# A change to a kernel

A Trainium2 kernel in Tile for eight cores. Each change is traced through the code before it is run; then its result is given, and at the end why.

## The inputs

From the reference program:

~~~python
kernel_name = 'mk_seq_preln_d1_jaxref_r8_c82277'
_drawn_inputs = setup_float32
def setup_float32(seed: int=0):
    np.random.seed(seed)
    _w = jnp.asarray
    def _L0_attn_setup():
        import jax, jax.numpy as jnp
        import numpy as np
        D_ATT_IN = 128
        NUM_HEADS = 16
        D_Q = 64
        D_V = 64
        D_MODEL = 128
        def _trunc_normal(key, shape, std):
            return jax.random.truncated_normal(key, -3.0, 3.0, shape, dtype=jnp.float32) * std
        key = jax.random.key(0)
        k_x, k_q, k_k, k_v, k_o = jax.random.split(key, 5)
        def init_w(k, out_f, in_f):
            s = np.sqrt(2.0 / (in_f + out_f))
            return _trunc_normal(k, (out_f, in_f), s)
        return {'in_features': jax.random.normal(k_x, (4, 256, D_ATT_IN), dtype=jnp.float32), 'w_q': init_w(k_q, NUM_HEADS * D_Q, D_ATT_IN), 'w_k': init_w(k_k, NUM_HEADS * D_Q, D_ATT_IN), 'w_v': init_w(k_v, NUM_HEADS * D_V, D_ATT_IN), 'w_o': init_w(k_o, D_MODEL, NUM_HEADS * D_V)}
    _L0_attn_in = _L0_attn_setup()
    def _L0_ffn_setup():
        import jax, jax.numpy as jnp
        import numpy as np
        E, K, D, H = (8, 2, 128, 256)
        B, S = (1, 128)
        def _grouped_swiglu(x_sorted, counts, w1, w2, w3):
            if hasattr(jax.lax, 'ragged_dot'):
                gs = counts.astype(jnp.int32)
                h = jax.nn.silu(jax.lax.ragged_dot(x_sorted, w1, gs)) * jax.lax.ragged_dot(x_sorted, w3, gs)
                return jax.lax.ragged_dot(h, w2, gs)
            pos = jnp.arange(x_sorted.shape[0])
            eid = jnp.searchsorted(jnp.cumsum(counts), pos, side='right')
            out = jnp.zeros((x_sorted.shape[0], w2.shape[-1]), x_sorted.dtype)
            for e in range(w1.shape[0]):
                xm = jnp.where((eid == e)[:, None], x_sorted, 0.0)
                he = jax.nn.silu(xm @ w1[e]) * (xm @ w3[e])
                out = out + he @ w2[e]
            return out
        key = jax.random.key(0)
        k0, k1, k2, k3, k4 = jax.random.split(key, 5)
        sD = 1.0 / np.sqrt(D)
        sH = 1.0 / np.sqrt(H)
        return {'hidden_states': jax.random.normal(k0, (B, S, D), jnp.float32), 'gate_w': jax.random.normal(k1, (E, D), jnp.float32) * sD, 'w1': jax.random.normal(k2, (E, D, H), jnp.float32) * sD, 'w2': jax.random.normal(k3, (E, H, D), jnp.float32) * sH, 'w3': jax.random.normal(k4, (E, D, H), jnp.float32) * sD}
    _L0_ffn_in = _L0_ffn_setup()
    _d = {'L0_attn_in_features': _L0_attn_in['in_features'], 'L0_attn_w_q': _L0_attn_in['w_q'], 'L0_attn_w_k': _L0_attn_in['w_k'], 'L0_attn_w_v': _L0_attn_in['w_v'], 'L0_attn_w_o': _L0_attn_in['w_o'], 'L0_ffn_gate_w': _L0_ffn_in['gate_w'], 'L0_ffn_w1': _L0_ffn_in['w1'], 'L0_ffn_w2': _L0_ffn_in['w2'], 'L0_ffn_w3': _L0_ffn_in['w3']}
    _x0 = _d['L0_attn_in_features']
    _d['L0_attn_in_features'] = jax.random.normal(jax.random.fold_in(jax.random.key(0), 1), (4, 1024, 128), dtype=_x0.dtype)
    del _x0
    return _d
def setup_float32(seed=0):
    import zlib
    import numpy as np
    out = dict(_drawn_inputs(seed))
    spreads = {}
    factors = {}
    for name, (base, spread) in spreads.items():
        noise = np.random.default_rng([zlib.crc32(name.encode()), seed]).standard_normal(out[name].shape)
        drawn = base * np.exp(spread * noise) if base else spread * noise
        out[name] = jnp.asarray(drawn.astype(out[name].dtype))
    for name, factor in factors.items():
        out[name] = (out[name] * factor).astype(out[name].dtype)
    return out
def setup_inputs():
    return {k: jnp.asarray(v).astype(jnp.bfloat16) for k, v in setup_float32(0).items()}
~~~

## The kernel

This version passes the check below.

~~~python
from contextlib import ExitStack
import concourse.bass as bass
from concourse import mybir
F32 = mybir.dt.float32
BF16 = mybir.dt.bfloat16
AF = mybir.ActivationFunctionType
OP = mybir.AluOpType
AX = mybir.AxisListType
ET = mybir.EngineType
NEG = -1e30
def input_shard_spec():
    return {"L0_attn_in_features": (("core_a", "core_b"), None, None)}
def kernel(tc, ins, outs):
    nc = tc.nc
    x = ins["L0_attn_in_features"]
    wq, wk, wv, wo = (ins["L0_attn_w_" + c] for c in "qkvo")
    gw, w1, w2, w3 = (ins["L0_ffn_" + c] for c in ("gate_w", "w1", "w2", "w3"))
    out = outs[0]
    act = nc.scalar.activation
    mm = nc.tensor.matmul
    vec, pool = nc.vector, nc.gpsimd
    with ExitStack() as es:
        cp = es.enter_context(tc.sbuf_pool(name="const", bufs=1))
        wp = es.enter_context(tc.sbuf_pool(name="work", bufs=10))
        psM = es.enter_context(tc.psum_pool(name="psM", bufs=1))
        psO = es.enter_context(tc.psum_pool(name="psO", bufs=2))
        psE = es.enter_context(tc.psum_pool(name="psE", bufs=3))
        psS = es.enter_context(tc.psum_pool(name="psS", bufs=2))
        xall = cp.tile([128, 4, 2, 128], BF16, name="xall")
        xr = x[0].rearrange("(t p r) d -> p t r d", t=4, r=2)
        wqs = cp.tile([128, 8, 128], BF16, name="wqs")
        wks = cp.tile([128, 8, 128], BF16, name="wks")
        wvs = cp.tile([128, 8, 128], BF16, name="wvs")
        wos = cp.tile([128, 128, 8], BF16, name="wos")
        gws = cp.tile([128, 128], BF16, name="gws")
        w1s = cp.tile([128, 8, 128, 2], BF16, name="w1s")
        w3s = cp.tile([128, 8, 128, 2], BF16, name="w3s")
        w2s = cp.tile([128, 8, 2, 128], BF16, name="w2s")
        xq = cp.tile([128, 4, 128], BF16, name="xq")
        xn = cp.tile([128, 8, 128], BF16, name="xn")
        xnT = cp.tile([128, 8, 128], BF16, name="xnT")
        A = cp.tile([128, 128], BF16, name="A")
        B = cp.tile([128, 128], BF16, name="B")
        woT = cp.tile([128, 8, 128], BF16, name="woT")
        gwT = cp.tile([128, 8], BF16, name="gwT")
        QT = cp.tile([128, 4, 128], BF16, name="QT")
        V = cp.tile([128, 8, 132], BF16, name="V")
        eps = cp.tile([128, 1], F32, name="eps")
        mhalf = cp.tile([128, 2], F32, name="mhalf")
        zero = cp.tile([128, 512], BF16, name="zero")
        ident = cp.tile([128, 128], BF16, name="ident")
        maskS = cp.tile([128, 2, 128], BF16, name="maskS")
        maskT = cp.tile([128, 2, 128], BF16, name="maskT")
        x1 = cp.tile([128, 4, 128], F32, name="x1")
        xn2 = cp.tile([128, 4, 128], BF16, name="xn2")
        xn2T = cp.tile([128, 4, 128], BF16, name="xn2T")
        wr = cp.tile([128, 4, 8], BF16, name="wr")
        rsm = cp.tile([128, 4], F32, name="rsm")
        every = cp.tile([128, 4, 8, 128], BF16, name="every")
        def bank(pl, tag, shape, dt=F32):
            return pl.tile(shape, dt, name=tag)
        def dummy(n, ap):
            for _ in range(n):
                mm(ap, zero[:, 0:128], zero[:], start=True, stop=True, skip_group_check=True)
        nc.scalar.preload_act_table_set("natural_log_exp_and_others")
        nc.sync.dma_start(out=xall[:, 0:2], in_=xr[:, 0:2])
        nc.scalar.dma_start(out=xall[:, 2:4], in_=xr[:, 2:4])
        nc.sync.dma_start(out=wks[:], in_=wk.rearrange("(p c) i -> p c i", c=8))
        nc.scalar.dma_start(out=wqs[:], in_=wq.rearrange("(p c) i -> p c i", c=8))
        nc.sync.dma_start(out=wos[:], in_=wo.rearrange("m (p c) -> m p c", c=8))
        nc.sync.dma_start(out=wvs[:], in_=wv.rearrange("(p c) i -> p c i", c=8))
        vec.memset(zero[:], 0.0)
        vec.memset(eps[:], 1e-5)
        vec.memset(V[:, :, 128:129], 1.0)
        vec.memset(gws[:], 0.0)
        nc.sync.dma_start(out=gws[0:8, :], in_=gw[:, :])
        nc.sync.dma_start(out=w1s[:], in_=w1.rearrange("e d (p c) -> d e p c", c=2))
        nc.sync.dma_start(out=w3s[:], in_=w3.rearrange("e d (p c) -> d e p c", c=2))
        nc.sync.dma_start(out=w2s[:], in_=w2.rearrange("e (p c) d -> p e c d", c=2))
        group = [list(range(8))]
        cc = es.enter_context(tc.collective(replica_groups=group, shared_outs=[every[:]], sems=4))
        xblk = [xall[:, j // 2, j % 2] for j in range(8)]
        with tc.manual_schedule(engines={ET.PE, ET.Activation, ET.DVE, ET.Pool}):
            h_ac = nc.scalar.snap(nc.scalar.partition_id() % 2, min_val=0, max_val=1)
            pool.memset(ident[:], 0.0)
            pool.affine_select(
                out=ident[:], in_=ident[:], compare_op=OP.not_equal, fill=1.0, base=0, pattern=[[-1, 128]], channel_multiplier=1
            )
            h_pl = pool.snap(pool.partition_id() % 2, min_val=0, max_val=1)
            mwS = cp.tile([128, 129], BF16, name="mwS")
            mwT = cp.tile([128, 129], BF16, name="mwT")
            pool.memset(mwS[:], 0.0)
            pool.affine_select(
                out=mwS[:], in_=mwS[:], compare_op=OP.is_ge, fill=NEG, base=0, pattern=[[-1, 129]], channel_multiplier=1
            )
            pool.memset(mwT[:], 0.0)
            pool.affine_select(
                out=mwT[:], in_=mwT[:], compare_op=OP.is_ge, fill=NEG, base=-1, pattern=[[1, 129]], channel_multiplier=-1
            )
            pool.tensor_copy(maskS[:, 0], mwS[:, 0:128])
            pool.tensor_copy(maskS[:, 1], mwS[:, bass.ds(1 - h_pl, 128)])
            pool.tensor_copy(maskT[:, 0], mwT[:, 1:129])
            pool.tensor_copy(maskT[:, 1], mwT[:, bass.ds(h_pl, 128)])
            pool.memset(mhalf[:], -0.5)
            st1 = cp.tile([128, 8, 6], F32, name="st1")
            mv1 = cp.tile([128, 8, 2], F32, name="mv1")
            ls1 = cp.tile([128, 8], F32, name="ls1")
            rs1 = cp.tile([128, 8], F32, name="rs1")
            def stats(js):
                for j in js:
                    vec.bn_stats(out=st1[:, j], in_=xblk[j])
            def aggr(js):
                for j in js:
                    vec.bn_aggr(out=mv1[:, j], in_=st1[:, j])
            def rstd(hf):
                c = slice(4 * hf, 4 * hf + 4)
                act(ls1[:, c], mv1[:, c, 1], AF.Ln, bias=eps[:])
                act(rs1[:, c], ls1[:, c], AF.Exp, scale=-0.5)
            nm1 = cp.tile([128, 8], F32, name="nm1")
            def shift(hf):
                c = slice(4 * hf, 4 * hf + 4)
                vec.scalar_tensor_tensor(nm1[:, c], mv1[:, c, 0], -1.0, rs1[:, c], OP.mult, OP.mult)
            def norm(e, js):
                for j in js:
                    e.tensor_scalar(xn[:, j], xblk[j], rs1[:, j : j + 1], nm1[:, j : j + 1], OP.mult, OP.add)
            a_ps = bank(psO, "o", [128, 128])
            wt0 = bank(psO, "o", [128, 512])
            dummy(9, wt0[:])
            stats(range(0, 4))
            aggr(range(0, 4))
            rstd(0)
            stats(range(4, 7))
            shift(0)
            norm(pool, (3,))
            norm(vec, (0, 1))
            act(xn[:, 2], xblk[2], AF.Identity, scale=rs1[:, 2:3], bias=nm1[:, 2:3])
            stats((7,))
            aggr(range(4, 8))
            for c in range(8):
                mm(a_ps[:], wqs[:, c], wks[:, c], start=c == 0, stop=c == 7)
            act(A[:], a_ps[:], AF.Copy, scale=1.0 / 32.0)
            t0 = bank(psM, "m", [128, 4, 128], BF16)
            for j in (0, 1, 2, 3):
                nc.tensor.transpose(t0[:, j], xn[:, j], ident[:])
            vec.tensor_copy(xnT[:, 0:4], t0[:])
            rstd(1)
            q0 = bank(psE, "e", [128, 2, 2, 128])
            mm(q0[:].rearrange("d t r q -> d (t r q)"), A[:], xnT[:, 0:4], start=True, stop=True)
            def q_copy(hf, q):
                nc.scalar.copy(
                    QT[:, 2 * hf : 2 * hf + 2], q[:, :, bass.ds(h_ac, 1), :].rearrange("d t a q -> d t (a q)")
                )
            q_copy(0, q0)
            shift(1)
            norm(pool, (7,))
            norm(vec, (4, 5, 6))
            pool.tensor_copy(xq[:], xall[:, :, bass.ds(h_pl, 1), :].rearrange("p t a d -> p t (a d)"))
            def scores(t, b):
                nk = 2 * t + 2
                n = min(4, nk - b)
                last = b + n == nk
                s = bank(psS, "s", [128, 4, 128])
                mm(s[:, 0:n], QT[:, t], xnT[:, b : b + n], start=True, stop=not last)
                if last:
                    mm(s[:, n - 2 : n], ident[:], maskS[:], start=False, stop=True)
                return s
            mx = cp.tile([128, 4, 2], F32, name="mx")
            ngm = cp.tile([128, 4], BF16, name="ngm")
            def rowmax(t, b, s):
                n = min(4, 2 * t + 2 - b)
                dst = mx[:, t, b // 4 : b // 4 + 1] if t >= 2 else ngm[:, t : t + 1]
                vec.tensor_reduce(dst, s[:, 0:n].rearrange("q j k -> q (j k)"), AX.X, OP.max, negate=True)
                if b == 4:
                    vec.tensor_tensor(ngm[:, t : t + 1], mx[:, t, 0:1], mx[:, t, 1:2], OP.min)
            def scores_t(t, b):
                nk = 2 * t + 2
                n = min(4, nk - b)
                st = bank(psE, "e", [128, 4, 128])
                for j in range(n):
                    mm(st[:, j], xnT[:, b + j], QT[:, t], start=j == 0, stop=False, skip_group_check=True)
                if b + n == nk:
                    mm(st[:, n - 2 : n], ident[:], maskT[:], start=False, stop=False, skip_group_check=True)
                return st
            def sub_max(t, b, st):
                n = min(4, 2 * t + 2 - b)
                mm(
                    st[:, 0:n],
                    ngm[:, t : t + 1].to_broadcast([128, 128]),
                    ident[:].unsqueeze(1).to_broadcast([128, n, 128]),
                    start=False,
                    stop=True,
                    skip_group_check=True,
                )
            pts = [cp.tile([128, 2 * t + 2, 128], BF16, name="pt%d" % t) for t in range(4)]
            def probs(t, b, st):
                n = min(4, 2 * t + 2 - b)
                act(pts[t][:, b : b + n], st[:, 0:n], AF.Exp)
            def attend(t):
                nk = 2 * t + 2
                o = bank(psO, "o", [128, 129])
                for j in range(nk):
                    mm(o[:], pts[t][:, j], V[:, j, 0:129], start=j == 0, stop=j == nk - 1)
                return o
            rds = [cp.tile([128, 1], F32, name="rd%d" % t) for t in range(4)]
            def denom(t, o):
                vec.reciprocal(rds[t][:], o[:, 128:129])
            def residual(t, o):
                vec.scalar_tensor_tensor(x1[:, t], o[:, 0:128], rds[t][:], xq[:, t], OP.mult, OP.add)
            def values(j0):
                v = bank(psM, "m", [128, 4, 128])
                for j in range(4):
                    mm(v[:, j], xnT[:, j0 + j], B[:], start=j == 0, stop=j == 3, skip_group_check=True)
                nc.scalar.copy(V[:, j0 : j0 + 4, 0:128], v[:])
            wa_ps = bank(psM, "m", [128, 4, 128], BF16)
            for c in range(4):
                nc.tensor.transpose(wa_ps[:, c], wos[:, :, c], ident[:])
            wb_ps = bank(psO, "o", [128, 4, 128], BF16)
            for c in range(4):
                nc.tensor.transpose(wb_ps[:, c], wos[:, :, 4 + c], ident[:])
            s0 = scores(0, 0)
            vec.tensor_copy(woT[:, 0:4], wa_ps[:])
            nc.scalar.copy(woT[:, 4:8], wb_ps[:])
            t1 = bank(psO, "o", [128, 4, 128], BF16)
            for j in range(4):
                nc.tensor.transpose(t1[:, j], xn[:, 4 + j], ident[:])
            s1 = scores(1, 0)
            rowmax(0, 0, s0)
            vec.tensor_copy(xnT[:, 4:8], t1[:])
            rowmax(1, 0, s1)
            b_ps = bank(psO, "o", [128, 128])
            for c in range(8):
                mm(b_ps[:], wvs[:, c], woT[:, c], start=c == 0, stop=c == 7)
            nc.scalar.copy(B[:], b_ps[:])
            q1 = bank(psE, "e", [128, 2, 2, 128])
            mm(q1[:].rearrange("d t r q -> d (t r q)"), A[:], xnT[:, 4:8], start=True, stop=True)
            q_copy(1, q1)
            st0 = scores_t(0, 0)
            sub_max(0, 0, st0)
            probs(0, 0, st0)
            values(0)
            g_ps = bank(psO, "o", [128, 128], BF16)
            nc.tensor.transpose(g_ps[:], gws[:], ident[:])
            vec.tensor_copy(gwT[:], g_ps[:, 0:8])
            s2a = scores(2, 0)
            rowmax(2, 0, s2a)
            s2b = scores(2, 4)
            rowmax(2, 4, s2b)
            st1_ = scores_t(1, 0)
            o0 = attend(0)
            sub_max(1, 0, st1_)
            probs(1, 0, st1_)
            s3a = scores(3, 0)
            denom(0, o0)
            residual(0, o0)
            s3b = scores(3, 4)
            rowmax(3, 0, s3a)
            st2a = scores_t(2, 0)
            o1 = attend(1)
            denom(1, o1)
            residual(1, o1)
            st2b = scores_t(2, 4)
            sub_max(2, 0, st2a)
            sub_max(2, 4, st2b)
            probs(2, 0, st2a)
            probs(2, 4, st2b)
            st2 = cp.tile([128, 4, 6], F32, name="st2")
            mv2 = cp.tile([128, 4, 2], F32, name="mv2")
            rs2 = cp.tile([128, 4], F32, name="rs2")
            def ln2_stats(hf):
                for t in (2 * hf, 2 * hf + 1):
                    vec.bn_stats(out=st2[:, t], in_=x1[:, t])
                for t in (2 * hf, 2 * hf + 1):
                    vec.bn_aggr(out=mv2[:, t], in_=st2[:, t])
                c = slice(2 * hf, 2 * hf + 2)
                if hf == 0:
                    act(rs2[:, c], mv2[:, c, 1], AF.Ln, bias=eps[:])
                    act(rs2[:, c], rs2[:, c], AF.Exp, scale=-0.5)
                else:
                    pool.tensor_scalar(rs2[:, c], mv2[:, c, 1], 1e-5, None, OP.add)
                    pool.tensor_tensor(rs2[:, c], rs2[:, c], mhalf[:], OP.pow)
            def ln2_apply(hf):
                for e, t in ((vec, 2 * hf), (vec, 2 * hf + 1)):
                    e.tensor_scalar(xn2[:, t], x1[:, t], mv2[:, t, 0:1], rs2[:, t : t + 1], OP.subtract, OP.mult)
            def ln2_turn(hf):
                tt = bank(psM, "m", [128, 2, 128], BF16)
                for u in range(2):
                    nc.tensor.transpose(tt[:, u], xn2[:, 2 * hf + u], ident[:])
                return tt
            def logits(hf):
                l = bank(psM, "m", [128, 2, 8])
                for u in range(2):
                    mm(l[:, u], xn2T[:, 2 * hf + u], gwT[:], start=u == 0, stop=u == 1, skip_group_check=True)
                return l
            def route_a(hf, l):
                k = str(hf)
                top = cp.tile([128, 2, 8], F32, name="top" + k)
                df = cp.tile([128, 2, 8], F32, name="df" + k)
                sl = cp.tile([128, 2, 8], F32, name="sl" + k)
                th = cp.tile([128, 2, 8], F32, name="th" + k)
                for u in range(2):
                    vec.max(out=top[:, u], in_=l[:, u])
                vec.tensor_tensor(df[:], l[:], top[:, :, 0:1].to_broadcast([128, 2, 8]), OP.subtract)
                vec.tensor_tensor(sl[:], l[:], top[:, :, 1:2].to_broadcast([128, 2, 8]), OP.is_ge)
                if hf == 0:
                    act(th[:], df[:], AF.Exp)
                else:
                    act(th[:], df[:], AF.Tanh, scale=0.5)
                return th, sl
            def route_b(hf, th, sl):
                k = str(hf)
                w = wr[:, 2 * hf : 2 * hf + 2]
                if hf == 0:
                    vec.tensor_tensor(w, th[:], sl[:], OP.mult)
                    return th
                ex = cp.tile([128, 2, 8], F32, name="ex" + k)
                dn = cp.tile([128, 2, 8], F32, name="dn" + k)
                vec.tensor_scalar(dn[:], th[:], -1.0, 1.0, OP.mult, OP.add)
                vec.reciprocal(dn[:], dn[:])
                vec.scalar_tensor_tensor(ex[:], th[:], 1.0, dn[:], OP.add, OP.mult)
                vec.tensor_tensor(w, ex[:], sl[:], OP.mult)
                return ex
            def route_sum(hf, ex):
                r = rsm[:, 2 * hf : 2 * hf + 2]
                vec.tensor_reduce(r, ex[:], AX.X, OP.add)
                vec.reciprocal(r, r)
            dg = [cp.tile([128, 8, 128], BF16, name="dg%d" % t) for t in range(4)]
            xw = [cp.tile([128, 8, 128], BF16, name="xw%d" % t) for t in range(4)]
            def diag(t, e0, e1, e):
                n = e1 - e0
                e.tensor_tensor(
                    dg[t][:, e0:e1],
                    ident[:].unsqueeze(1).to_broadcast([128, n, 128]),
                    wr[:, t, e0:e1].unsqueeze(2).to_broadcast([128, n, 128]),
                    OP.mult,
                )
            def weigh(t, e0, e1, copy, pre=0, where=(psE, "e")):
                ps = bank(*where, [128, 4, 128])
                dummy(pre, ps[:].rearrange("p e q -> p (e q)"))
                n = e1 - e0
                mm(ps[:, 0:n], xn2[:, t], dg[t][:, e0:e1], start=True, stop=True)
                copy(xw[t][:, e0:e1], ps[:, 0:n])
            ln2_stats(0)
            rowmax(3, 4, s3b)
            st3a = scores_t(3, 0)
            values(4)
            st3b = scores_t(3, 4)
            sub_max(3, 0, st3a)
            sub_max(3, 4, st3b)
            ln2_apply(0)
            probs(3, 0, st3a)
            probs(3, 4, st3b)
            tt = ln2_turn(0)
            vec.tensor_copy(xn2T[:, 0:2], tt[:])
            o2 = attend(2)
            l0 = logits(0)
            r0 = route_a(0, l0)
            o3 = attend(3)
            denom(2, o2)
            nc.scalar.preload_act_table_set("silu_and_others")
            w0 = route_b(0, *r0)
            denom(3, o3)
            def up(t, k, ws, rhs, pl, tag):
                h = bank(pl, tag, [128, 2, 2, 128])
                for e in range(2):
                    for c in range(2):
                        mm(
                            h[:, e, c],
                            ws[:, 2 * k + e, :, c],
                            rhs(2 * k + e),
                            start=e == 0 and c == 0,
                            stop=e == 1 and c == 1,
                            skip_group_check=True,
                        )
                return h
            def up1(t, k):
                h = up(t, k, w1s, lambda e: xn2T[:, t], psE, "e")
                s = wp.tile([128, 2, 2, 128], BF16, name="s")
                act(s[:], h[:], AF.Silu)
                return s
            def up3(t, k, s):
                h = up(t, k, w3s, lambda e: xw[t][:, e], psS, "s")
                g = wp.tile([128, 2, 2, 128], BF16, name="g")
                vec.tensor_tensor(g[:], h[:], s[:], OP.mult)
                return g
            def down(y, k, g):
                for e in range(2):
                    for c in range(2):
                        mm(
                            y[:],
                            g[:, e, c],
                            w2s[:, 2 * k + e, c],
                            start=k == 0 and e == 0 and c == 0,
                            stop=k == 3 and e == 1 and c == 1,
                        )
            outv = out.rearrange("b (t p hh) d -> t p b (hh d)", t=4, hh=2)
            def finish(t, y):
                mine = cp.tile([128, 128], BF16, name="mine%d" % t)
                vec.scalar_tensor_tensor(mine[:], y[:], rsm[:, t : t + 1], x1[:, t], OP.mult, OP.add)
                inc = cc.remote_dma_broadcast_einops(
                    every[:, t], mine[:], remote_sem=cc.sems[t], repeat="R p f -> S p R f"
                )
                cc.wait_inc(cc.sems[t], inc, acquire=[every[:, t]])
                nc.sync.dma_start(out=outv[t], in_=every[:, t].rearrange("p (b hh) d -> p b (hh d)", hh=2))
            state = {}
            def apply1():
                ln2_apply(1)
            def turn1():
                tt1 = ln2_turn(1)
                vec.tensor_copy(xn2T[:, 2:4], tt1[:])
            def route1a():
                state["r"] = route_a(1, logits(1))
            def route1b():
                state["w"] = route_b(1, *state["r"])
                diag(2, 0, 2, vec)
                diag(2, 2, 4, pool)
                diag(2, 4, 8, pool)
                diag(3, 0, 4, pool)
                diag(3, 4, 8, pool)
            def route1c():
                route_sum(1, state["w"])
                route_sum(0, w0)
            steps = [(t, k) for t in range(4) for k in range(4)]
            ss, gs, ys = {}, {}, {}
            sc = nc.scalar.copy
            LEAD = 3
            diag(0, 0, 2, vec)
            diag(0, 2, 4, pool)
            diag(0, 4, 8, pool)
            ss[0] = up1(*steps[0])
            residual(2, o2)
            residual(3, o3)
            ss[1] = up1(*steps[1])
            vcopy = nc.vector.tensor_copy
            weigh(0, 0, 2, vcopy, 2, where=(psS, "s"))
            ln2_stats(1)
            weigh(0, 2, 4, sc, where=(psM, "m"))
            diag(1, 0, 4, pool)
            diag(1, 4, 8, pool)
            ss[2] = up1(*steps[2])
            hooks = {
                0: [lambda: weigh(0, 4, 8, sc)],
                1: [apply1],
                2: [turn1, lambda: weigh(1, 0, 4, sc)],
                3: [route1a, lambda: weigh(1, 4, 8, sc)],
                4: [route1b],
                5: [route1c],
                7: [lambda: weigh(2, 0, 2, sc)],
                8: [lambda: weigh(2, 2, 4, sc)],
                9: [lambda: weigh(2, 4, 8, sc)],
                11: [lambda: weigh(3, 0, 4, sc)],
                12: [lambda: weigh(3, 4, 8, sc)],
            }
            nxt = LEAD
            for i in range(len(steps) + 2):
                if i < len(steps):
                    t, k = steps[i]
                    gs[i] = up3(t, k, ss.pop(i))
                if i == len(steps) - 2:
                    finish(2, ys[2])
                for h in hooks.get(i, ()):
                    h()
                if nxt < len(steps):
                    ss[nxt] = up1(*steps[nxt])
                    nxt += 1
                if i >= 2:
                    t, k = steps[i - 2]
                    if k == 0:
                        ys[t] = bank(psO, "o", [128, 128])
                    down(ys[t], k, gs.pop(i - 2))
                    if k == 3 and t != 2:
                        finish(t, ys[t])
~~~

## The check

Each version is built for the chip and then run in the instruction-level simulator with its race detector on. The run must end, and the outputs must be finite and agree with the reference within bounds. A version can fail by a data race, a semaphore race, a deadlock, NaN or inf, wrong values, a read of memory that it has not written, or a refusal by the build. The simulator fills memory that was never written with NaN and refuses most reads of bytes that still belong to an earlier tile. Tile gives a tile its slot at its first write; tiles of one tag take their slots in the order in which the code first writes them, while other ready work may be reordered; a deadlock over slots is found when the kernel is built.

## Change 1, to the kernel above

~~~diff
--- before.py
+++ after.py
@@ -291,38 +291,34 @@
                 for u in range(2):
                     mm(l[:, u], xn2T[:, 2 * hf + u], gwT[:], start=u == 0, stop=u == 1, skip_group_check=True)
                 return l
+            top = cp.tile([128, 4, 8], F32, name="top")
+            df = cp.tile([128, 4, 8], F32, name="df")
+            sl = cp.tile([128, 4, 8], F32, name="sl")
+            th = cp.tile([128, 2, 8], F32, name="th")
+            dn = cp.tile([128, 2, 8], F32, name="dn")
+            ex = cp.tile([128, 4, 8], F32, name="ex")
             def route_a(hf, l):
-                k = str(hf)
-                top = cp.tile([128, 2, 8], F32, name="top" + k)
-                df = cp.tile([128, 2, 8], F32, name="df" + k)
-                sl = cp.tile([128, 2, 8], F32, name="sl" + k)
-                th = cp.tile([128, 2, 8], F32, name="th" + k)
+                c = slice(2 * hf, 2 * hf + 2)
                 for u in range(2):
-                    vec.max(out=top[:, u], in_=l[:, u])
-                vec.tensor_tensor(df[:], l[:], top[:, :, 0:1].to_broadcast([128, 2, 8]), OP.subtract)
-                vec.tensor_tensor(sl[:], l[:], top[:, :, 1:2].to_broadcast([128, 2, 8]), OP.is_ge)
+                    vec.max(out=top[:, 2 * hf + u], in_=l[:, u])
+                vec.tensor_tensor(df[:, c], l[:], top[:, c, 0:1].to_broadcast([128, 2, 8]), OP.subtract)
+                vec.tensor_tensor(sl[:, c], l[:], top[:, c, 1:2].to_broadcast([128, 2, 8]), OP.is_ge)
                 if hf == 0:
-                    act(th[:], df[:], AF.Exp)
+                    act(ex[:, c], df[:, c], AF.Exp)
                 else:
-                    act(th[:], df[:], AF.Tanh, scale=0.5)
-                return th, sl
-            def route_b(hf, th, sl):
-                k = str(hf)
-                w = wr[:, 2 * hf : 2 * hf + 2]
+                    act(th[:], df[:, c], AF.Tanh, scale=0.5)
+            def route_b(hf):
                 if hf == 0:
-                    vec.tensor_tensor(w, th[:], sl[:], OP.mult)
-                    return th
-                ex = cp.tile([128, 2, 8], F32, name="ex" + k)
-                dn = cp.tile([128, 2, 8], F32, name="dn" + k)
-                vec.tensor_scalar(dn[:], th[:], -1.0, 1.0, OP.mult, OP.add)
+                    vec.tensor_tensor(wr[:, 0:2], ex[:, 0:2], sl[:, 0:2], OP.mult)
+                    return
+                act(dn[:], th[:], AF.Copy, scale=-1.0, bias=1.0)
                 vec.reciprocal(dn[:], dn[:])
-                vec.scalar_tensor_tensor(ex[:], th[:], 1.0, dn[:], OP.add, OP.mult)
-                vec.tensor_tensor(w, ex[:], sl[:], OP.mult)
-                return ex
-            def route_sum(hf, ex):
-                r = rsm[:, 2 * hf : 2 * hf + 2]
-                vec.tensor_reduce(r, ex[:], AX.X, OP.add)
-                vec.reciprocal(r, r)
+                pool.tensor_scalar(th[:], th[:], 1.0, None, OP.add)
+                pool.tensor_tensor(ex[:, 2:4], th[:], dn[:], OP.mult)
+                pool.tensor_tensor(wr[:, 2:4], ex[:, 2:4], sl[:, 2:4], OP.mult)
+            def route_sum():
+                vec.tensor_reduce(rsm[:], ex[:], AX.X, OP.add)
+                vec.reciprocal(rsm[:], rsm[:])
             dg = [cp.tile([128, 8, 128], BF16, name="dg%d" % t) for t in range(4)]
             xw = [cp.tile([128, 8, 128], BF16, name="xw%d" % t) for t in range(4)]
             def diag(t, e0, e1, e):
@@ -353,11 +349,11 @@
             vec.tensor_copy(xn2T[:, 0:2], tt[:])
             o2 = attend(2)
             l0 = logits(0)
-            r0 = route_a(0, l0)
+            route_a(0, l0)
             o3 = attend(3)
             denom(2, o2)
             nc.scalar.preload_act_table_set("silu_and_others")
-            w0 = route_b(0, *r0)
+            route_b(0)
             denom(3, o3)
             def up(t, k, ws, rhs, pl, tag):
                 h = bank(pl, tag, [128, 2, 2, 128])
@@ -408,32 +404,41 @@
                 tt1 = ln2_turn(1)
                 vec.tensor_copy(xn2T[:, 2:4], tt1[:])
             def route1a():
-                state["r"] = route_a(1, logits(1))
+                route_a(1, logits(1))
             def route1b():
-                state["w"] = route_b(1, *state["r"])
-                diag(2, 0, 2, vec)
+                route_b(1)
+                diag(2, 0, 2, pool)
                 diag(2, 2, 4, pool)
                 diag(2, 4, 8, pool)
                 diag(3, 0, 4, pool)
                 diag(3, 4, 8, pool)
-            def route1c():
-                route_sum(1, state["w"])
-                route_sum(0, w0)
+            def spread(t, e0, where):
+                ps = bank(*where, [128, 2, 128])
+                for i in range(2):
+                    e = e0 + i
+                    mm(
+                        ps[:, i],
+                        wr[:, t, e : e + 1].to_broadcast([128, 128]),
+                        ident[:],
+                        start=i == 0,
+                        stop=i == 1,
+                        skip_group_check=True,
+                    )
+                vec.tensor_tensor(
+                    xw[t][:, e0 : e0 + 2], ps[:], xn2T[:, t].unsqueeze(1).to_broadcast([128, 2, 128]), OP.mult
+                )
             steps = [(t, k) for t in range(4) for k in range(4)]
             ss, gs, ys = {}, {}, {}
             sc = nc.scalar.copy
             LEAD = 3
-            diag(0, 0, 2, vec)
-            diag(0, 2, 4, pool)
             diag(0, 4, 8, pool)
             ss[0] = up1(*steps[0])
+            ss[1] = up1(*steps[1])
             residual(2, o2)
+            spread(0, 0, (psS, "s"))
+            spread(0, 2, (psM, "m"))
             residual(3, o3)
-            ss[1] = up1(*steps[1])
-            vcopy = nc.vector.tensor_copy
-            weigh(0, 0, 2, vcopy, 2, where=(psS, "s"))
             ln2_stats(1)
-            weigh(0, 2, 4, sc, where=(psM, "m"))
             diag(1, 0, 4, pool)
             diag(1, 4, 8, pool)
             ss[2] = up1(*steps[2])
@@ -443,12 +448,11 @@
                 2: [turn1, lambda: weigh(1, 0, 4, sc)],
                 3: [route1a, lambda: weigh(1, 4, 8, sc)],
                 4: [route1b],
-                5: [route1c],
-                7: [lambda: weigh(2, 0, 2, sc)],
-                8: [lambda: weigh(2, 2, 4, sc)],
-                9: [lambda: weigh(2, 4, 8, sc)],
-                11: [lambda: weigh(3, 0, 4, sc)],
-                12: [lambda: weigh(3, 4, 8, sc)],
+                6: [route_sum, lambda: weigh(2, 0, 2, sc)],
+                7: [lambda: weigh(2, 2, 4, sc)],
+                8: [lambda: weigh(2, 4, 8, sc)],
+                10: [lambda: weigh(3, 0, 4, sc)],
+                11: [lambda: weigh(3, 4, 8, sc)],
             }
             nxt = LEAD
             for i in range(len(steps) + 2):
~~~

### Trace

**Step 1. The hunks.**
- Routing scratch: `top`, `df`, `sl`, `ex` become single `[128, 4, 8]` tiles in `cp`, and `th`, `dn` become `[128, 2, 8]`. `route_a` indexes them by `c = slice(2 * hf, 2 * hf + 2)`. For `hf == 0` the exponential goes to `ex[:, 0:2]`.
- `route_b(1)`: `dn` is now made by an ACT Copy. `th + 1`, `ex[:, 2:4]` and `wr[:, 2:4]` are made on Pool.
- `route_sum()` takes no argument and fills all of `rsm` from all of `ex`.
- Calls `route_a(0, l0)` and `route_b(0)` lose their return values.
- `diag(2, 0, 2)` moves to Pool. `route1c` goes away. A new `spread` uses one bank of psS "s" or psM "m", plus `wr`, `ident`, `xn2T` and `xw[0]`.
- Prologue: `diag(0, 0, 2)` and `diag(0, 2, 4)` go, and two `spread` calls replace two `weigh` calls. `up1` of step 1 moves before `residual(2, o2)`.
- Hooks: key 5 disappears, `route_sum` goes to key 6, and the `weigh` calls of t = 2 and 3 move one trip earlier.

**Step 2. Scratch for hf = 0.** `vec.max(out=top[:, 0 + u], in_=l[:, u])` writes top 0 and 1. `df[:, 0:2]` and `sl[:, 0:2]` read those and `l0`. ACT then writes `ex[:, 0:2]`, and `wr[:, 0:2]` is the product with `sl[:, 0:2]`. Shapes are [128, 2, 8] throughout. Each vector instruction has a single PSUM input, `l[:]`, which meets the Trainium skill's PSUM rule of at most one. The Exp stands before `preload_act_table_set("silu_and_others")` in ACT order, as before.

**Step 3. Scratch for hf = 1.** Is anything of the first half overwritten? Slots 2:4 are separate from 0:2, and `th` is written only for hf = 1. ACT Tanh writes `th`; ACT Copy gives `dn = 1 - th`; vector takes the reciprocal in place; Pool writes `th + 1` in place, after the Copy has read `th`. Then `ex[:, 2:4] = (1 + th) / (1 - th)`, which is exp(df) for `th = tanh(df/2)`. The top expert has df = 0, so th = 0 and ex = 1. The algebra matches the old `scalar_tensor_tensor`. Pool operands are all SBUF, so its ban on PSUM is kept. The Copy has an immediate scale and bias; the Trainium skill describes ACTIVATE as func(scale * in + bias), with both allowed as immediates. Crossings between engines are ordered by Tile through the tile accesses.

**Step 4. Does `spread` compute what `weigh` did?** The stationary operand is `wr[:, t, e : e + 1].to_broadcast([128, 128])` and the moving one is `ident[:]`. So `ps[d, i, q]` = sum over p of wr[p, t, e] * ident[p, q] = wr[q, t, e]. Multiplying by `xn2T[:, t]`, whose element is xn2[q, d], gives xw[d, e, q]. The old `weigh` gave the sum over p of xn2[p, d] * dg[p, e, q], the same number. For i = 0 `start=True` clears the bank's bits; for i = 1 the other 128 columns have clear bits and overwrite. The output is 2 * 128 * 4 = 1024 bytes, inside one 2 KiB bank. The values are right.

**Step 5. Who writes `wr`, `xn2T` and `xw[0]` in time?** `route_b(0)` writes `wr[:, 0:2]` and `vec.tensor_copy(xn2T[:, 0:2], tt[:])` fills `xn2T`, both earlier in the code. `spread(0, 0)` fills experts 0 and 1, `spread(0, 2)` fills 2 and 3, and hook 0's `weigh(0, 4, 8, sc)` fills 4 to 7 from `diag(0, 4, 8, pool)`, which stays. `up3` at i = 0 reads experts 0 and 1, i = 1 reads 2 and 3, i = 2 reads 4 and 5. Every piece precedes its reader, and the removed `dg[0][:, 0:4]` has no remaining reader.

**Step 6. Slots.** psS "s" has 2 slots, last held by s3a and s3b; `rowmax(3, 0, s3a)` and `rowmax(3, 4, s3b)` release them without needing anything from `spread`. psM "m" has one slot, held by `l0` until the vector reads in `route_a(0)`, also earlier. `spread(0, 2)` is released by its own vector multiply, ahead of `ln2_stats(1)`; the next psM user is `ln2_turn(1)` at hook 2. Two `up1` calls in a row take psE slots that ACT Silu frees. No cycle appears.

**Step 7. Moved diag and weigh for t = 2, 3.** `route1b` at i = 4 issues every `diag` of t = 2 and 3 on Pool, after Pool's own `wr[:, 2:4]`. `weigh(2, 0, 2)` comes at i = 6, `(2, 2, 4)` at 7, `(2, 4, 8)` at 8. `up3` for t = 2 starts at i = 8 with experts 0 and 1, and needs 4 and 5 at i = 10. For t = 3, `weigh` comes at 10 and 11, and the reader starts at i = 12. These are in time.

**Step 8. Who writes `rsm` before `finish` reads it?** `finish(t, y)` contains `vec.scalar_tensor_tensor(mine[:], y[:], rsm[:, t : t + 1], x1[:, t], OP.mult, OP.add)`. It is called by `if k == 3 and t != 2: finish(t, ys[t])` with `t, k = steps[i - 2]`.

Trips by hand:
- i = 2: steps[0] = (0, 0), down only.
- i = 3 and 4: (0, 1) and (0, 2), down only.
- i = 5: steps[3] = (0, 3), so k == 3 and t = 0. `finish(0, ys[0])` is issued here.
- i = 6: the hooks run `route_sum`.

Earlier, key 5 held `route1c`, and the loop runs its hooks before the `down` block, so `rsm` was complete before `finish(0)`. Now `hooks.get(5, ())` is empty. The only writers of `rsm` are the two instructions of `route_sum()`: `vec.tensor_reduce(rsm[:], ex[:], AX.X, OP.add)` and `vec.reciprocal(rsm[:], rsm[:])`. The tile is created by `cp.tile([128, 4], F32, name="rsm")` with no memset and no earlier write.

**Step 9. Could the scheduler rescue this order?** DVE is among the engines of `tc.manual_schedule`, and both accesses are on DVE. Dependencies are tracked from the traced order, so the later `tensor_reduce` is a write after the read, not a source for it. No edge makes `finish(0)` wait for a value that is traced afterwards. The read of `rsm[:, 0:1]` therefore meets bytes no instruction has written. If it were let through, NaN would go into `mine0` and the broadcast to `every[:, 0]`.

**Step 10. The other `finish` calls.** `finish(1)` comes at i = 9, `finish(2)` at i = 14, and `finish(3)` at i = 17, all after hook 6. Only t = 0 is affected.

**Step 11. Weighing.** The one fault found is the read of `rsm[:, 0:1]` at i = 5, one trip before its first write at i = 6; it holds on every schedule. NaN in the output would be its consequence, met later than the read itself. The forecast is a failure by reading memory never written.

Verdict before the run: it reads memory that it has not written, or goes out of bounds (chance of passing: 3 in 100).

### Result

The version read memory that it had not written, or went out of bounds.

~~~text
concourse.bass_interp.WorkerFailure: Worker process crashed during simulation: 1 (exit code 1), 2 (exit code 1), 3 (exit code 1), 4 (exit code 1), 5 (exit code 1), 6 (exit code 1), 7 (exit code 1), 8 (exit code 1)
Worker 1 raised RuntimeError: Attempt to read data for sbuf tensor rsm_140 (id: 34) accessed memory that's uninitialized
(The other workers' errors are in this exception's `raised`, and on stderr.)
~~~

## Trying a fix

Step 8 of the trace found this fault: worker 1's "uninitialized" read of `rsm_140` is the read of `rsm[:, 0:1]` in `finish(0, ys[0])` on trip 5. The change moved the sums to key 6, and `route_b(1)` on trip 4 already allows key 5.

~~~diff
--- before.py
+++ after.py
@@ -449,5 +449,6 @@
                 3: [route1a, lambda: weigh(1, 4, 8, sc)],
                 4: [route1b],
-                6: [route_sum, lambda: weigh(2, 0, 2, sc)],
+                5: [route_sum],
+                6: [lambda: weigh(2, 0, 2, sc)],
                 7: [lambda: weigh(2, 2, 4, sc)],
                 8: [lambda: weigh(2, 4, 8, sc)],
~~~

On trip 5 the hooks run before the `down` block, so both writes of `rsm` precede `finish(0)`. Their source `ex` is complete: columns 0:2 come from `route_a(0)`, columns 2:4 from `route_b(1)` on trip 4. The move adds no tile, slot or engine cycle, since `route_sum` waits only for Pool work already issued. What remains is a value or race fault that the first failure hid in the Pool routing or `spread`; their algebra and order check out, so a pass is likely. Chance of passing: 93 in 100.

The patched version passed the check.

The run confirms that the patch cures the fault; the patched version was not run on a chip. It gives up the change's placing of the sum one trip later, so DVE waits on trip 5 for Pool's `ex[:, 2:4]`, which `finish(0)` does not need. `4: [route1b, route_sum]` would also precede the read.

## Why change 1 failed

The rule applied here, that the vector read of `rsm[:, 0:1]` needs a write earlier in the code, comes from the code order and the message. In the first kernel `route_sum(0, w0)` stood under key 5, and hooks run before `down` and `finish` within a trip, so the write came ahead of the read.

Nothing in the code guards a chip: `finish(0)` would scale `y` by whatever bytes lay in that column and broadcast the result to `every[:, 0]`.

The trace in hindsight. Step 8 decided it, and step 9 rightly follows it to a read with no earlier writer. Rechecked: the `spread` algebra and its 1024 bytes, the `weigh` trips 6, 7, 8, 10 and 11 against readers from i = 8 and 12, and `finish` at i = 9, 14 and 17. The patched version keeps the `spread`, ACT Copy and Pool routing lines, so its pass supports steps 2 to 7 in the simulator only. No second fault showed.

To carry over. When a hook-driven loop has producers merged or moved to a later trip, work out by hand the trip of each consumer, here `finish(0)` at i = 5 through `steps[i - 2]`, and compare it, by trip and by order within the trip, with the first write of the bytes it reads.
